# A change to a kernel

A Trainium2 kernel in raw Bass. Each change is traced through the code before it is run; then its result is given, and at the end why.

## The inputs

The reference program's inputs, by name, type and shape:

~~~text
L0_attn_x: float32 [8, 512, 128]
L0_attn_W_q: float32 [128, 128]
L0_attn_W_dkv: float32 [128, 32]
L0_attn_W_uk: float32 [32, 128]
L0_attn_W_uv: float32 [32, 128]
L0_attn_W_o: float32 [128, 128]
L0_attn_ln_gamma: float32 [32]
L0_attn_ln_beta: float32 [32]
L0_ffn_router_weight: float32 [32, 128]
L0_ffn_router_bias: float32 [32]
L0_ffn_gate_w: float32 [32, 64, 128]
L0_ffn_up_w: float32 [32, 64, 128]
L0_ffn_down_w: float32 [32, 128, 64]
L0_ffn_shared_gate_w: float32 [128, 128]
L0_ffn_shared_up_w: float32 [128, 128]
L0_ffn_shared_down_w: float32 [128, 128]
L1_attn_w_ln1: float32 [128]
L1_attn_w_ln2: float32 [128]
L1_attn_W_qkvz: float32 [128, 3072]
L1_attn_W_ba: float32 [128, 16]
L1_attn_conv_w: float32 [2048, 4]
L1_attn_dt_bias: float32 [8]
L1_attn_A_log: float32 [8]
L1_attn_gate_norm_w: float32 [128]
L1_attn_W_out: float32 [1024, 128]
L1_attn_W_router: float32 [128, 8]
L1_attn_W_gate_e: float32 [8, 128, 64]
L1_attn_W_up_e: float32 [8, 128, 64]
L1_attn_W_down_e: float32 [8, 64, 128]
L1_ffn_w_router: float32 [128, 8]
L1_ffn_w1: float32 [8, 128, 512]
L1_ffn_b1: float32 [8, 512]
L1_ffn_w2: float32 [8, 512, 128]
L1_ffn_b2: float32 [8, 128]
~~~

## The kernel

This version passes the check below. Parts that the changes do not touch are left out, as marked.

~~~python
from contextlib import ExitStack
import numpy as np
import concourse.bass as bass
from concourse import mybir
F32 = mybir.dt.float32
BF16 = mybir.dt.bfloat16
ALU = mybir.AluOpType
ACT = mybir.ActivationFunctionType
AX = mybir.AxisListType.X
P = 128
LOOPS = 8
B, S, D = 8, 512, 128
NT = S // P
# ... lines 14 to 19 left out
HK, HV = 4, 8
NQKV = 2 * HK + HV
# ... lines 22 to 34 left out
WEIGHTS = {
    "Wq": ([D, D], F32), "Wqr": ([D, D], F32), "Wdkv": ([D, LAT], F32), "Wuk": ([LAT, D], F32),
    "Wukr": ([LAT, D], F32), "Wuv": ([LAT, D], F32), "Wo": ([D, D], F32), "gam": ([LAT, 1], F32),
# ... lines 38 to 43 left out
    "ln1": ([D, 1], F32), "ln2": ([D, 1], F32), "Wqkvz": ([D, (NQKV + HV) * P], F32), "Wba": ([D, 2 * HV], F32),
    "convw": ([P, NQKV, 4], F32), "dtb": ([P, HV], F32), "alog": ([P, HV], F32), "gnw": ([P, 1], F32),
# ... lines 46 to 48 left out
    "upto": ([P, P], F32), "after": ([P, P], F32), "ones": ([P, P], F32),
    "blk": ([P, P], F32), "floor": ([P, 4 * P], F32), "pick": ([P, 2, 32], F32),
}
FIRST = ("Wq", "Wqr", "Wdkv", "Wuk", "Wukr", "Wuv", "Wo", "gam", "bet", "rw0", "rb0", "cos", "sin", "maskq", "maskt", "grank",
         "gate0", "up0", "down0", "sg", "su", "sd", "sel0", "pick")
MIDDLE = ("gate0", "up0", "down0", "sg", "su", "sd", "sel0", "pick")
LATE = ("Wqkvz", "Wba", "convw", "r1", "ge1", "ue1", "de1", "sel1", "rf", "b1", "b2", "upto", "after", "ones", "blk",
# ... lines 56 to 62 left out
    def at(self, b, n, ahead=0):
        return self.sem, b * self.per + (n + self.base + ahead * self.per)
# ... lines 65 to 74 left out
def schedule_l0():
# ... lines 76 to 94 left out
        if g:
            order.append(("pv", g - 1))
    order += [("pv", NQ - 1), ("nd",), ("attn_out",)]
    assert n == NH * NT, n
# ... lines 99 to 107 stand in the diff
        steps = []
        for _ in range(n):
            steps.append(("fh", made[0]))
            made[0] += 1
            if made[0] - made[1] > 1:
                steps.append(("fo", made[1]))
                made[1] += 1
        return steps
# ... lines 116 to 118 left out
    order = [("qkv", 0), ("taps", 0), ("gg",), ("qkv", 2), ("silu", 0), ("gc",), ("taps", 2), ("qkv", 4), ("silu", 2), ("taps", 4), ("ssq", 0)]
    order += [("qkv", 6), ("silu", 4), ("taps", 6), ("ssq", 2), ("silu", 6), ("scan", 0), ("ssq", 4), ("ssq", 6), ("stat",)]
    order += [("scan", 1), ("gam",), ("prep", 0), ("prep", 1), ("qkv", 8), ("prep", 2), ("prep", 3), ("rr",), ("qkv", 10)]
    order += [("taps", 8)] + ffn(2) + [("taps", 10)] + ffn(2) + [("silu", 8), ("qkv", 12), ("taps", 12), ("silu", 10), ("qkv", 14)]
    order += [("taps", 14), ("silu", 12), ("wfT",), ("silu", 14), ("cz", 0), ("cz", 1), ("stat2",), ("cv", 0), ("sub", 0)]
    order += ffn(5) + [("sub", 1), ("facc", 0)] + ffn(4) + [("sub", 2), ("facc", 1)] + ffn(3) + [("sub", 3), ("facc", 2)]
    order += ffn(1) + [("cz", 2), ("cz", 3)] + ffn(3) + [("facc", 3)] + ffn_rest() + [("facc", 4)]
    steps = lambda c, *sts: [("inv", c, half, st) for st in sts for half in range(2)] if c < NT else []
    order += steps(0, 0, 1, 2, 3)
    for c in range(NT):
        last = c - 1
        order += [("sw", c)] + ([("nrm2", last, 0)] if c else []) + steps(c, 4) + [("so1", c), ("kt", c)] + steps(c, 5)
        order += ([("nrm2", last, 1)] if c else []) + [("sdl", c)] + steps(c + 1, 0) + [("ss", c)]
        order += ([("ct", last)] if c else []) + steps(c + 1, 1) + [("so2", c), ("nrm0", c)] + steps(c + 1, 2) + [("nrm1", c)]
        if c < NT - 1:
            order += ([("swo", last)] if c else []) + [("cv", c + 1)] + steps(c + 1, 3)
    order += [("swo", NT - 2)]
    order += ffn(4) + [("nrm2", NT - 1, 0), ("nrm2", NT - 1, 1)] + ffn(1) + [("ct", NT - 1), ("facc", 5)] + ffn(1) + [("swo", NT - 1), ("h1",)] + ffn(3)
# ... lines 137 to 140 left out
def build(nc, x_in, w_last, out, weights, scratch, per, sizes):
# ... lines 142 to 145 left out
    with ExitStack() as ctx:
# ... lines 147 to 155 left out
        W = {n: sb("w_" + n, shape, dt) for n, (shape, dt) in WEIGHTS.items() if n not in FIRST}
        bank = [ctx.enter_context(nc.psum_tensor(f"bank{i}", [P, 512], F32)) for i in range(8)]
# ... lines 158 to 162 left out
        at = [0]
# ... lines 164 to 212 left out
        at[0] = l0_end - 10 * S
        SG = cut([2, S]); HDT = cut([2, S])
        assert at[0] <= l0_end
        at[0] = 0
# ... lines 217 to 223 left out
        sse = cut([NT, 8]); rr = cut([NT, 8]); rk2 = cut([NT, HK]); rq2 = cut([NT, HK]); rqs = cut([NT, HK]); rn = cut([NT, HK])
# ... lines 225 to 240 left out
        CV = cut([4, S])
        end = at[0]
        at[0] = here
        L64 = [cut([4, P]) for _ in range(2)]
        X = [cut([4 * P]) for _ in range(2)]
        A = [cut([4 * P]) for _ in range(2)]
# ... lines 247 to 250 left out
        SG1, HDT1, HID1 = CV, coreT.rearrange("p (u a) b -> p u (a b)", u=2), GH
        wr = lf; wt1 = wfT
        names = """x_in d_mid d_x1 d_w0 d_w1 d_gs d_gr d_n d_blk d_xs d_xt d_xu a_xr g_init weights_a weights_m weights_b setup_v setup_a out_ready out_dma
            v_link v_tlink v_flink v_var g_rstd v_xn p_xnT a_xnT p_q p_lat v_q v_k v_lat p_latT v_latT p_k p_v a_v
            v_lvar g_lrstd a_lexp v_lsfc v_w0 p_w0T v_w96 v_qs3 v_ks3 d_scrq d_scrk d_q d_k
# ... lines 256 to 262 stand in the diff
            p_gate1 p_up1 p_wb1 a_sg1 v_hid1 p_down1 p_fh a_gh p_fo v_fo v_mid v_link1""".split()
        s = {n: sig(n) for n in names}
        reuse = [n for n in names if n[:2] in ("p_", "a_", "v_", "g_") and n != "g_init"]
        s.update({n: sig(n, reuse[i] if i < len(reuse) else None) for i, n in enumerate(late_names)})
        L0, L1 = schedule_l0(), schedule_l1()
        ticks = []
        def wait_alone(engine, sem, value):
            engine.wait_ge(sem, value)
            engine.tensor_tensor(tick[:, len(ticks) % 96:len(ticks) % 96 + 1], nhalf[:, 0:1], nhalf[:, 0:1], ALU.add)
# ... lines 272 to 288 left out
        def _(sp_):
# ... lines 290 to 300 left out
            def scratch_in(b, k):
                if k:
                    sp_.wait_ge(*s["p_score"].at(b, 12 * NQ))
                for name, scr, dst, kinds in (("q", scrq, QS, QSPLIT), ("k", scrk, KS, KSPLIT)):
                    if name == "k":
                        sp_.wait_ge(*s["d_scrk"].at(b, 32, k))
                    for hh in range(2):
                        for t, kind in enumerate(kinds):
# ... lines 309 to 314 left out
            with sp_.Fori(0, LOOPS) as b:
# ... lines 316 to 318 left out
                for half, landed in enumerate(("d_m", "d_m2")):
# ... lines 320 to 335 left out
            with sp_.Fori(0, LOOPS) as b:
# ... lines 337 to 352 left out
                for pair in range(2):
                    sp_.wait_ge(*s["v_prep"].at(b, 4 * pair + 4))
                    for k in range(NB):
                        for src, offset, count in blocks(NTr, k, [(pair, 1)]):
                            sp_.dma_start(scratch_blocks(scrn, offset, count), src).then_inc(*s["d_n"].up16)
# ... lines 358 to 364 left out
                for k in range(NB):
                    for dst, offset, count in blocks(XT, k, [(0, 1)]):
                        sp_.dma_start(dst, scratch_blocks(scrx, offset, count)).then_inc(*s["d_xt"].up16)
                for k in range(NB):
                    for dst, offset, count in blocks(XT, k, [(1, 1)]):
                        sp_.dma_start(dst, scratch_blocks(scrx, offset, count)).then_inc(*s["d_xu"].up16)
# ... lines 371 to 380 left out
        def _(pe):
# ... lines 382 to 429 left out
            with pe.Fori(0, LOOPS) as b:
                met = {}
                def need(name, n):
                    if met.get(name, 0) < n:
                        pe.wait_ge(*s[name].at(b, n))
                        met[name] = n
                def after(name, n, i):
                    need(name, n)
                    return bank[i]
# ... lines 439 to 504 left out
                def pv(g):
# ... lines 506 to 508 left out
                    bk = after(*(("v_os", g) if g else ("v_hid", PR0)), 6)
# ... lines 510 to 517 left out
                def nd():
                    need("a_p", 12 * NQ)
                    for i in (1, 0):
                        for g in range(NQ):
                            need("v_os", g + 1)
# ... lines 523 to 532 left out
                steps = {"gu": gu, "wbd": wbd, "max": smax, "maxrows": maxrows, "exp": score, "pv": pv, "nd": nd,
                         "attn_out": attn_out, "fT": later(fT), "fq": later(fq), "flat": later(flat), "flatT": later(flatT),
                         "fk": later(fk), "fv": later(fv), "fw": later(fw)}
                for step in L0:
                    steps.get(step[0], nothing)(*step[1:])
# ... lines 538 to 546 left out
            def gr(b, k):
# ... lines 548 to 550 left out
                last.then_inc(*s["p_rf"].up)
            def gzT(b, k):
                pe.wait_ge(*s["v_lm"].at(b, 1, k))
# ... lines 554 to 563 left out
            with pe.Fori(0, LOOPS) as b:
                met = {}
                def need(name, n):
                    if met.get(name, 0) < n:
                        pe.wait_ge(*s[name].at(b, n))
                        met[name] = n
                def after(name, n, i):
                    need(name, n)
                    return bank[i]
                pe.wait_ge(*s["v_hid1"].at(b, 0))
# ... lines 574 to 580 stand in the diff
                    pe.wait_ge(*s["v_g"].at(b, 1))
                    bk = bank[0]
                    g2 = gg.rearrange("p a b -> p (a b)")
                    mm(bk[:, 0:32], W["upto"][:], g2, start=True, stop=True)
                    mm(bk[:, 32:64], W["after"][:], g2, start=True, stop=True)
                    mm(bk[:, 64:96], W["ones"][:], g2, start=True, stop=True)
                    tr(bk[0:32, 128:256], g2).then_inc(*s["p_gc"].up)
                def wfT_():
                    pe.wait_ge(*s["v_wf"].at(b, 1))
                    bk = after("v_prep", 2 * NT, 0)
                    for t in range(NT):
                        last = tr(bk[0:EF, t * P:(t + 1) * P], wf[:, t, :])
                    last.then_inc(*s["p_wfT"].up)
                def ssq(m0):
                    for m in (m0, m0 + 1):
                        pe.wait_ge(*s["a_sq"].at(b, m + 1))
# ... lines 597 to 599 left out
                        last.then_inc(*s["p_ss"].up)
                def prep(c):
                    cs = slice(c * P, (c + 1) * P)
                    for i in range(2):
                        bk = after(*(("v_prep", 2 * c - 1 + i) if c else (("a_eG", 1), ("v_sse", 1))[i]), i)
                        if c == 0 and i == 0:
                            need("a_qkv", 2 * HK)
# ... lines 607 to 610 left out
                        last.then_inc(*s["p_kk"].up)
                def cz(c):
                    for i in range(2):
                        bk = after(*(("a_sz", 2 * c - 1 + i) if c else (("v_wfT", 1), ("v_prep", 2 * NT))[i]), i)
                        w = (NQKV + 4 * i) * P
                        mm(bk[:, :], zT[:, c * P:(c + 1) * P], W["Wqkvz"][:, w:w + 4 * P], start=True, stop=True
                           ).then_inc(*s["p_z"].up)
                def cv(c):
# ... lines 619 to 625 stand in the diff
                def inv(c, half, st):
                    a, v, up = f"a_inv{half}", f"v_inv{half}", s[f"p_inv{half}"]
                    a0, v0 = INV_A * c, INV_V * c
                    hs = [4 * half + j for j in range(4)]
                    c4 = [slice(j * P, (j + 1) * P) for j in range(4)]
                    q4 = [slice(j * 64, (j + 1) * 64) for j in range(4)]
# ... lines 632 to 638 stand in the diff
                        need("g_L", 2 * c + half + 1)
                        need(a, a0 + 1)
                        for j, h in enumerate(hs):
                            last = mm(bk[:, c4[j]], L64[half][:, j, :], X[half][:, c4[j]], start=True, stop=True)
                    elif st == 2:
                        need(a, a0 + 2)
                        for j, h in enumerate(hs):
                            last = mm(bk[:, c4[j]], A[half][:, c4[j]], XT[:, c, h, :], start=True, stop=True)
                    elif st == 3:
                        need(v, v0 + 2)
                        for j, h in enumerate(hs):
                            last = tr(bk[:, c4[j]], XT[:, c, h, :])
                    elif st == 4:
                        need(a, a0 + 3)
                        for j, h in enumerate(hs):
                            last = mm(bk[:, q4[j]], NTr[0:64, c, h, :], X[half][0:64, q4[j]], start=True, stop=True,
                                      tile_position=(0, 0))
                    else:
                        need(a, a0 + 4)
                        for j, h in enumerate(hs):
                            last = mm(bk[:, q4[j]], A[half][64:P, j * 64:j * 64 + P], XT[64:P, c, h, 64:P], start=True, stop=True,
                                      tile_position=(64, 0))
                    last.then_inc(*up.up)
                def sw(c):
                    if c:
                        for i in range(2):
                            bk = after("v_S", 2 * (c - 1) + i + 1, i)
# ... lines 666 to 669 left out
                def so1(c):
                    if c:
                        for i in range(2):
                            bk = after("a_vb", 2 * c + i + 1, 4 + i)
# ... lines 674 to 677 left out
                def kt(c):
                    if c < NT - 1:
                        bk = after(*(("a_gh", 20), ("v_kd", 2), ("a_ct", 2))[c], 7)
# ... lines 681 to 683 left out
                def sdl(c):
                    rhs = R if c else vb
                    for i in range(2):
                        if c == 0:
                            need("a_vb", i + 1)
                        need(f"v_inv{i}", INV_V * (c + 1))
                        bk = after(*(("v_R", 2 * (c - 1) + i + 1) if c else ("a_sz", 2 * NT - 1 + i)), i)
# ... lines 691 to 694 left out
                def ss(c):
                    if c < NT - 1:
                        for i in range(2):
                            need("v_kd", 2 * c + i + 1)
                            bk = after("a_u", 2 * c + i + 1, i)
# ... lines 700 to 703 left out
                def so2(c):
                    for i in range(2):
                        need("a_u", 2 * c + i + 1)
                        bk = after(*(("a_o1", 2 * (c - 1) + i + 1) if c else ("a_vb", i + 1)), 4 + i)
# ... lines 708 to 711 left out
                def ct(c):
                    for i in range(2):
                        pe.wait_ge(*s["v_core"].at(b, 2 * c + i + 1))
                        if i:
                            need("v_kd", 2 * min(c + 2, NT - 1))
                        bk = bank[7] if i else after(*(("v_h", c) if c else ("v_fo", 20)), 6)
# ... lines 718 to 726 left out
                def ffn_hid(f):
# ... lines 728 to 730 left out
                    elif f == 20:
                        need("v_inv0", INV_V * NT)
                    else:
                        need("a_gh", f)
                    if k == 0:
                        pe.wait_ge(*s[f"d_w{e % 2}"].at(b, 16 * (e // 2 + 1)))
                    mm(bank[HBANK[e]][:, :], wring[:, e % 2, k * P:(k + 1) * P], xn1T, start=True, stop=True
                       ).then_inc(*s["p_fh"].up)
                def ffn_out(f):
# ... lines 740 to 746 stand in the diff
                                  wring[:, e % 2, FC * P + k * D:FC * P + (k + 1) * D],
                                  start=(k == 0 and t == 0), stop=(k == FC - 1), skip_group_check=True)
                    last.then_inc(*s["p_fo"].up)
                def h2():
                    bk = after("a_u", 2 * NT - 1, 0)
# ... lines 752 to 755 left out
                def h4():
                    pe.wait_ge(*s["v_hT"].at(b, 1))
                    bk = after("a_u", 2 * NT, 1)
# ... lines 759 to 761 left out
                    need("a_ct", 2 * NT)
# ... lines 763 to 765 left out
                def h5():
                    pe.wait_ge(*s["v_w1r"].at(b, 1))
                    bk = after("v_hT", 1, 0)
# ... lines 769 to 777 left out
                def moe1(p):
                    bk = after(*((("v_lm1", 1), ("a_gh", EF * FC))[p] if p < 2 else ("a_sg1", p - 1)), 1 + p % 2)
                    mm(bk[:, :], W["ge1"][:, p, :], hT, start=True, stop=True).then_inc(*s["p_gate1"].up)
                    bk = after(*((("v_fo", 28), ("v_fo", 32))[p] if p < 2 else ("v_hid1", 2 * p - 3)), 5 - 2 * (p % 2))
# ... lines 782 to 784 left out
                    bk = after(*((("v_o", 2 * NT - 1), ("v_h", NT))[p] if p < 2 else ("v_hid1", 2 * p - 2)), 4 + 2 * (p % 2))
# ... lines 786 to 788 left out
                steps = {"qkv": qkv, "ssq": ssq, "prep": prep, "cz": cz, "cv": cv, "inv": inv, "fh": ffn_hid, "fo": ffn_out, "sw": sw, "kt": kt, "ct": ct,
                         "so1": so1, "sdl": sdl, "so2": so2, "ss": ss, "swo": swo, "h2": h2, "h4": h4, "h5": h5, "moe1": moe1,
# ... lines 791 to 793 left out
                for step in L1:
                    steps.get(step[0], nothing)(*step[1:])
        @block.scalar
        def _(act):
            fn = nc.scalar.activation
# ... lines 799 to 802 left out
            fn(neg_a[:, :], W["alog"][:], ACT.Exp).then_inc(s["setup_a"].sem, 1)
            act.wait_ge(s["setup_v"].sem, 2)
            def fT(b, k):
                act.wait_ge(*s["p_xnT"].at(b, 1, k))
                fn(xnT, bank[4][:, :], ACT.Copy).then_inc(*s["a_xnT"].up)
            def flatT(b, k):
                act.wait_ge(*s["v_lat"].at(b, 1, k))
                fn(sc0.rearrange("p a b -> p (a b)"), bank[5][:, 128:256], ACT.Exp, scale=-1.0).then_inc(*s["a_lexp"].up)
            ahead_of_loop(fT, flatT)
            with act.Fori(0, LOOPS) as b:
                act.wait_ge(*s["v_x1"].at(b, 0))
                fn(xr[:, :, :], x[:, :, :], ACT.Copy).then_inc(*s["a_xr"].up)
# ... lines 815 to 817 left out
                fn(V32[:, :, :, 0:HD], bank[5][:, :].rearrange("p (t h d) -> p t h d", t=NT, h=NH), ACT.Copy
                   ).then_inc(*s["a_v"].up)
                def gu(p):
# ... lines 821 to 823 left out
                    fn(SG[:, p % 2, :], bank[1][:, :], ACT.Silu).then_inc(*s["a_sg"].up)
                def expo(g, i):
# ... lines 826 to 831 left out
                    fn(PT[:, slot, col:col + w], bank[SBANK[n % 4]][:, 0:w], ACT.Exp, scale=float(HD) ** -0.5).then_inc(*s["a_p"].up)
                steps = {"gu": gu, "exp": expo, "fT": lambda: fT(b, 1), "flatT": lambda: flatT(b, 1)}
                for step in L0:
                    steps.get(step[0], nothing)(*step[1:])
            act.wait_ge(s["weights_b"].sem, 16 * len(LATE))
            act.wait_ge(*s["v_x1"].at(LOOPS, 0))
            def gT(b, k):
                act.wait_ge(*s["p_xn1T"].at(b, 1, k))
                fn(xn1T, bank[0][:, :], ACT.Copy).then_inc(*s["a_xn1T"].up)
            def gend(b, k):
                act.wait_ge(*s["v_lm"].at(b, 1, k))
                fn(lf, lf, ACT.Exp).then_inc(*s["a_fe"].up)
                act.wait_ge(*s["p_ba"].at(b, 1, k))
                fn(ba, bank[0][:, 0:64].rearrange("p (t n) -> p t n", t=NT), ACT.Exp, scale=-1.0).then_inc(*s["a_eb"].up)
                act.wait_ge(*s["v_ab"].at(b, 1, k))
                fn(sp, sp, ACT.Exp, scale=-1.0).then_inc(*s["a_eab"].up)
                act.wait_ge(*s["a_eab"].at(b, 1, k))
                fn(sp, sp, ACT.Ln, bias=1.0).then_inc(*s["a_sp"].up)
            ahead_of_loop(gT, gend)
            with act.Fori(0, LOOPS) as b:
                act.wait_ge(*s["v_hid1"].at(b, 0))
                def qkv(m0):
                    for m in (m0, m0 + 1):
                        act.wait_ge(*s["p_qkv"].at(b, m + 1))
                        if m >= 4:
                            act.wait_ge(*s["a_qkv"].at(b, m - 3))
                        fn(CV[:, m % 4, :], bank[2 + m % 4][:, :], ACT.Copy, scale=W["convw"][:, m, 3:4]
# ... lines 859 to 865 stand in the diff
                        act.wait_ge(*s["a_qkv"].at(b, m + 1))
                        if m >= 2:
                            act.wait_ge(*s["p_ss"].at(b, m - 1))
                        fn(SQ[:, m % 2, :], qkT[:, m, :], ACT.Square).then_inc(*s["a_sq"].up)
                def gam():
                    act.wait_ge(*s["v_gT"].at(b, 1))
                    fn(eG.rearrange("p a b c -> p (a b c)"), bank[0][:, 0:96], ACT.Exp).then_inc(*s["a_eG"].up)
                    for i in range(2 * NT):
                        act.wait_ge(*s["v_scan"].at(b, i + 1))
                        fn(Gam[:, i, :], Gam[:, i, :], ACT.Exp).then_inc(*s["a_gam"].up)
                def cz(c):
                    if c == 2:
                        act.wait_ge(*s["d_xs"].at(b, 16))
                    for i in range(2):
                        act.wait_ge(*s["p_z"].at(b, 2 * c + i + 1))
                        fn(sz(c)[:, 4 * i:4 * i + 4, :].rearrange("p a b -> p (a b)"), bank[i][:, :], ACT.Silu
                           ).then_inc(*s["a_sz"].up)
                def cv(c):
                    if c == 0:
                        act.wait_ge(*s["v_st"].at(b, 2))
# ... lines 886 to 889 left out
                    for i in range(2):
                        act.wait_ge(*s["p_vt"].at(b, 2 * c + i + 1))
                        for kh in range(2):
                            last = fn(vb[:, 4 * i + 2 * kh:4 * i + 2 * kh + 2, :].rearrange("p a b -> p (a b)"),
                                      bank[4 + i][:, kh * 2 * P:(kh + 1) * 2 * P], ACT.Copy,
                                      scale=rn[:, c, 2 * i + kh:2 * i + kh + 1])
                        last.then_inc(*s["a_vb"].up)
                def inv(c, half, st):
                    p0, up, bk = INV_P * c, s[f"a_inv{half}"], bank[2 + half]
                    quad = bk[:, :].rearrange("p (a b) -> p a b", a=4)[0:64, :, 0:64]
                    todo = {0: (X[half], bk[:, :]), 1: (A[half], bk[:, :]),
                            3: (X[half][0:64, 0:256].rearrange("p (a b) -> p a b", a=4), quad),
                            4: (A[half][64:P, 0:256], bk[64:P, 0:256])}
                    if st in todo:
                        act.wait_ge(*s[f"p_inv{half}"].at(b, p0 + st + 1))
                        fn(*todo[st], ACT.Copy).then_inc(*up.up)
                def so1(c):
                    if c:
                        for i in range(2):
                            act.wait_ge(*s["p_o1"].at(b, 2 * (c - 1) + i + 1))
                            for j in range(4):
                                h = 4 * i + j
                                last = fn(o1s[:, h, :], bank[4 + i][:, j * P:(j + 1) * P], ACT.Copy,
                                          scale=eG[:, 0, c, h:h + 1])
                            last.then_inc(*s["a_o1"].up)
                def sdl(c):
                    if c:
                        act.wait_ge(*s["p_o2"].at(b, 2 * c))
                    for i in range(2):
                        act.wait_ge(*s["p_dl"].at(b, 2 * c + i + 1))
                        fn(u[:, 4 * i:4 * i + 4, :].rearrange("p a b -> p (a b)"), bank[i][:, :], ACT.Copy
                           ).then_inc(*s["a_u"].up)
                def ct(c):
                    if c:
                        act.wait_ge(*s["p_wout"].at(b, c))
                    for i in range(2):
                        act.wait_ge(*s["p_ct"].at(b, 2 * c + i + 1))
                        fn(coreT[:, 4 * i:4 * i + 4, :].rearrange("p a b -> p (a b)"), bank[6 + i][:, :], ACT.Copy
                           ).then_inc(*s["a_ct"].up)
                def ffn(f):
# ... lines 930 to 934 left out
                    fn(GH[:, f % 2, :], bank[HBANK[f // FC]][:, :], ACT.Gelu_apprx_tanh, bias=W["b1"][:, f:f + 1]
                       ).then_inc(*s["a_gh"].up)
                def h4():
                    act.wait_ge(*s["v_lm1"].at(b, 1))
                    fn(lf, lf, ACT.Exp).then_inc(*s["a_fe1"].up)
                def moe1(p):
                    act.wait_ge(*s["p_gate1"].at(b, p + 1))
                    if p >= 2:
                        act.wait_ge(*s["v_hid1"].at(b, 2 * (p - 2) + 1))
                    fn(SG1[:, p % 2, :], bank[1 + p % 2][:, :], ACT.Silu).then_inc(*s["a_sg1"].up)
                steps = {"qkv": qkv, "silu": silu, "gam": gam, "cz": cz, "cv": cv, "inv": inv, "so1": so1, "sdl": sdl,
                         "ct": ct, "fh": ffn, "h4": h4, "moe1": moe1, "gT": lambda: gT(b, 1), "gend": lambda: gend(b, 1)}
                for step in L1:
                    steps.get(step[0], nothing)(*step[1:])
        @block.gpsimd
        def _(pool):
            tt = nc.gpsimd.tensor_tensor
            pool.wait_ge(s["setup_v"].sem, 2)
# ... lines 953 to 958 left out
            def powers(b, k):
                pool.wait_ge(*s["v_var"].at(b, 1, k))
                tt(rstd[:, :], var4[:, :], nhalf[:, 0:NT], ALU.pow).then_inc(*s["g_rstd"].up)
                pool.wait_ge(*s["v_lvar"].at(b, 1, k))
                tt(rstd2, var42, nhalf[:, 0:NT], ALU.pow).then_inc(*s["g_lrstd"].up)
# ... lines 964 to 968 left out
            def gn(b, k):
                pool.wait_ge(*s["v_var1"].at(b, 1, k))
                tt(rstd[:, :], var4[:, :], nhalf[:, 0:NT], ALU.pow).then_inc(*s["g_rstd1"].up)
            def gx(b, k):
                pool.wait_ge(*s["v_ms1"].at(b, 1, k))
# ... lines 974 to 979 stand in the diff
                       ).then_inc(*s["g_rr"].up)
                def gam():
                    pool.wait_ge(*s["v_st"].at(b, 1))
                    for i in range(2 * NT):
                        pool.wait_ge(*s["a_gam"].at(b, i + 1))
                        g4 = Gam[:, i, :].rearrange("p (a b) -> p a b", a=4)
                        scale = nlam[:, i // 2, 4 * (i % 2):4 * (i % 2) + 4].unsqueeze(2).broadcast_to((P, 4, P))
                        tt(g4, g4, scale, ALU.mult).then_inc(*s["g_gam"].up)
                def inv(c, half, st):
# ... lines 989 to 995 stand in the diff
                        tt(L64[half], NTr[:, c, 4 * half:4 * half + 4, :], W["blk"][:].unsqueeze(1).broadcast_to((P, 4, P)),
                           ALU.mult).then_inc(*s["g_L"].up)
                def nrm0(c):
                    if c:
                        pool.wait_ge(*s["p_ct"].at(b, 2 * c))
                    for i in range(2):
                        pool.wait_ge(*s["v_o"].at(b, 2 * c + i + 1))
                        part = oo[:, 4 * i:4 * i + 4, :]
                        tt(core[:, 4 * i:4 * i + 4, :], part, part, ALU.mult).then_inc(*s["g_so"].up)
                def nrm1(c):
                    pool.wait_ge(*s["v_sr"].at(b, c + 1))
                    tt(rc8, so8, nhalf[:, 0:8], ALU.pow).then_inc(*s["g_rc"].up)
# ... lines 1008 to 1014 stand in the diff
        @block.vector
        def _(dve):
            v = nc.vector
            for buf, value in ((W96, 0.0), (W96b, 0.0), (nhalf, -0.5), (top4, PAD), (top2, PAD),
# ... lines 1019 to 1025 left out
            v.tensor_scalar(W["ln1"][:], W["ln1"][:], 1.0, None, ALU.add)
            v.tensor_scalar(W["ln2"][:], W["ln2"][:], 1.0, None, ALU.add)
            v.tensor_scalar(W["Wout"][:], W["Wout"][:], W["gnw"][:, 0:1], None, ALU.mult).then_inc(s["setup_v"].sem, 1)
            dve.wait_ge(s["setup_v"].sem, 2)
            def norm_stats(link, src, st, m, out4, eps):
# ... lines 1031 to 1036 left out
                return v.tensor_scalar(out4, m[:, :, 1], eps, None, ALU.add)
# ... lines 1038 to 1057 left out
            def chain(name, b, k):
                def link(ins, alone=False):
                    ins.then_inc(*s[name].up)
# ... lines 1061 to 1072 left out
            def fq(b, k):
# ... lines 1074 to 1076 left out
                v.tensor_tensor(qf, qf, qf2, ALU.add).then_inc(*s["v_q"].up)
# ... lines 1078 to 1091 left out
                v.tensor_scalar(latT, bank[4][0:LAT, :], W["gam"][:, 0:1], W["bet"][:, 0:1], ALU.mult, ALU.add
                                ).then_inc(*s["v_latT"].up)
# ... lines 1094 to 1098 left out
            def fk(b, k):
# ... lines 1100 to 1103 left out
                v.tensor_tensor(kf, kf, kf2, ALU.add).then_inc(*s["v_k"].up)
                dve.wait_ge(*s["v_k"].at(b, 1, k))
                split3(link, kf, kf2, ks3).then_inc(*s["v_ks3"].up)
            def froute(b, k):
# ... lines 1108 to 1116 left out
                own = g3.unsqueeze(3).broadcast_to((P, NT, G0, G0))
# ... lines 1118 to 1143 left out
            def dve_steps(b, k):
# ... lines 1145 to 1161 left out
                def smax(n):
# ... lines 1163 to 1166 left out
                    v.tensor_tensor_reduce(bk[:, 0:w], bk[:, 0:w], W["maskq"][:, S - w:S], 1.0, PAD,
                                           ALU.add, ALU.max, mx[:, col:col + 1]).then_inc(*s["v_max"].up)
# ... lines 1169 to 1197 left out
            def first_part(b, k):
                steps = dve_steps(b, k)
                for step in L0[:turn]:
                    steps.get(step[0], nothing)(*step[1:])
            def second_part(b, k):
                steps = dve_steps(b, k)
# ... lines 1204 to 1216 left out
            def ms(link, src, ready):
                for t in range(NT):
                    last = v.tensor_tensor_reduce(junk[:, t, :], src[:, t, :], src[:, t, :], 1.0, 0.0, ALU.mult, ALU.add,
                                                  ssq[:, t:t + 1])
                link(last)
                v.tensor_scalar(ssq, ssq, 1.0 / D, EPS1, ALU.mult, ALU.add).then_inc(*s[ready].up)
# ... lines 1223 to 1226 left out
            def softmax_end(link):
                link(v.tensor_reduce(red4, lf, AX, ALU.add))
# ... lines 1229 to 1232 left out
            def gn(b, k):
                dve.wait_ge(*s["d_x1"].at(b, 16 + 16 * k))
                norm_stats(chain("v_glink", b, k), x1, stats, mv, var4[:, :], EPS0).then_inc(*s["v_var1"].up)
            def gx(b, k):
# ... lines 1237 to 1241 left out
                ms(chain("v_glink", b, k), xn1, "v_ms1")
# ... lines 1243 to 1246 left out
            def gr(b, k):
                dve.wait_ge(*s["p_rf"].at(b, 1, k))
                softmax_shift(chain("v_glink", b, k), bank[0][:, 0:NT * EF].rearrange("p (t n) -> p t n", t=NT), "v_lm")
# ... lines 1250 to 1252 left out
            def gend(b, k):
                link = chain("v_glink", b, k)
                dve.wait_ge(*s["a_eb"].at(b, 1, k))
                ps = bank[0][:, 0:64].rearrange("p (t n) -> p t n", t=NT)
                link(v.tensor_tensor(aab, ps[:, :, HV:2 * HV], W["dtb"][:].unsqueeze(1).broadcast_to((P, NT, HV)), ALU.add))
                link(v.tensor_scalar(sp, aab, -1.0, None, ALU.mult))
                v.tensor_tensor(sp, sp, aab, ALU.max).then_inc(*s["v_ab"].up)
                link(v.tensor_scalar(beta, ba[:, :, 0:HV], 1.0, None, ALU.add))
                v.reciprocal(beta, beta)
                v.tensor_scalar(aab, aab, 0.0, None, ALU.max)
                dve.wait_ge(*s["a_fe"].at(b, 1, k))
                softmax_end(link)
                v.tensor_tensor(wf, pad8[:, :, 0:EF], mrf[:, :, 0:EF], ALU.mult).then_inc(*s["v_wf"].up)
            ahead_of_loop(gn, gx, gz, gr, gzT, gend)
            with dve.Fori(0, LOOPS) as b:
                link = chain("v_link1", b, 0)
                def gc():
                    dve.wait_ge(*s["a_sp"].at(b, 1))
                    link(v.tensor_tensor(aab, aab, sp, ALU.add))
                    v.tensor_tensor(gg, aab, neg_a[:, :].unsqueeze(1).broadcast_to((P, NT, HV)), ALU.mult
                                    ).then_inc(*s["v_g"].up)
                def gcT():
                    dve.wait_ge(*s["p_gc"].at(b, 1))
                    v.tensor_copy(gT[:, 1:P], bank[0][0:NT * HV, 129:256]).then_inc(*s["v_gT"].up)
                def wfT_():
# ... lines 1278 to 1289 stand in the diff
                                                         op0=ALU.mult, op1=ALU.add)
                            ins.then_inc(*(s["v_tap"] if k < 3 else s["v_cv"]).up)
                pairs = lambda a: a.unsqueeze(2).broadcast_to((P, HK, 2))
                v8 = lambda a: a.rearrange("p (k r) -> p k r", r=2)
                def scan(half):
                    dve.wait_ge(*s["d_gr"].at(b, 16 * NT))
                    for i in range(NT * half, NT * half + NT):
                        v.tensor_tensor_scan(Gam[:, i, :], Gam[:, i, :], W["floor"][:], 0.0, ALU.add, ALU.max
                                             ).then_inc(*s["v_scan"].up)
                def stat():
                    dve.wait_ge(*s["p_ss"].at(b, 2 * HK))
                    v.tensor_scalar(sse.rearrange("p a b -> p (a b)"), bank[1][:, 0:8 * NT], EPS1, None, ALU.add
                                    ).then_inc(*s["v_sse"].up)
                    dve.wait_ge(*s["v_sse"].at(b, 1))
# ... lines 1304 to 1307 left out
                    v.scalar_tensor_tensor(out=b4(nlam), in0=rk2b, scalar=-1.0, in1=b4(beta), op0=ALU.mult, op1=ALU.mult
                                           ).then_inc(*s["v_st"].up)
                def stat2():
                    dve.wait_ge(*s["v_st"].at(b, 1))
# ... lines 1312 to 1314 left out
                    dve.wait_ge(*s["g_rr"].at(b, 1))
                    v.tensor_scalar(rqs, rr[:, :, 0:HK], float(P) ** -0.5, None, ALU.mult)
                    v.tensor_tensor(rn, sse[:, :, HK:2 * HK], rr[:, :, HK:2 * HK], ALU.mult).then_inc(*s["v_st"].up)
                def prep(c):
                    for i in range(2):
                        dve.wait_ge(*s["p_kk"].at(b, 2 * c + i + 1))
                        dve.wait_ge(*s["g_gam"].at(b, 2 * c + i + 1))
# ... lines 1322 to 1326 left out
                        last.then_inc(*s["v_prep"].up)
                def sub(i):
# ... lines 1329 to 1332 left out
                    for k in range(*SUBS[i]):
# ... lines 1334 to 1337 left out
                        last = v.tensor_tensor(Xs[:, 0:n, n:BS], Xs[:, 0:n, n:BS], pr, ALU.add)
# ... lines 1339 to 1342 left out
                def inv(c, half, st):
# ... lines 1344 to 1389 left out
                def so2(c):
                    for i in range(2):
                        dve.wait_ge(*s["p_o2"].at(b, 2 * c + i + 1))
                        dst = oo[:, 4 * i:4 * i + 4, :].rearrange("p a b -> p (a b)")
                        if c:
                            dve.wait_ge(*s["a_o1"].at(b, 2 * (c - 1) + i + 1))
                            v.tensor_tensor(dst, o1s[:, 4 * i:4 * i + 4, :].rearrange("p a b -> p (a b)"),
                                            bank[4 + i][:, :], ALU.subtract).then_inc(*s["v_o"].up)
                        else:
                            v.tensor_scalar(dst, bank[4 + i][:, :], -1.0, None, ALU.mult).then_inc(*s["v_o"].up)
                def nrm1(c):
# ... lines 1401 to 1406 left out
                    v.tensor_scalar(so8, so8, 1.0 / (P * P), EPS1, ALU.mult, ALU.add).then_inc(*s["v_sr"].up)
# ... lines 1408 to 1419 left out
                def swo(c):
                    dve.wait_ge(*s["p_wout"].at(b, c + 1))
                    v.tensor_tensor(zz[:, c, :], xn1[:, c, :], bank[6][:, 0:P], ALU.add).then_inc(*s["v_h"].up)
                def accumulate(e):
                    dve.wait_ge(*s["p_fo"].at(b, FC * e + FC))
                    dve.wait_ge(*(s["v_fo"].at(b, 4 * e) if e else s["out_dma"].at(b, 0)))
                    if e > 5:
                        dve.wait_ge(*s["v_mid"].at(b, 1))
                    for t in range(NT):
                        ps = bank[OBANK[e]][:, t * P:(t + 1) * P]
                        if e == 0:
                            v.tensor_scalar(facc[:, t, :], ps, wf[:, t, 0:1], None, ALU.mult).then_inc(*s["v_fo"].up)
                        else:
                            v.scalar_tensor_tensor(out=facc[:, t, :], in0=ps, scalar=wf[:, t, e:e + 1],
                                                   in1=facc[:, t, :], op0=ALU.mult, op1=ALU.add).then_inc(*s["v_fo"].up)
                def h1():
                    dve.wait_ge(*s["v_h"].at(b, NT))
                    link(v.tensor_tensor(x1[:, :, :], x1[:, :, :], zz, ALU.add))
                    dve.wait_ge(*s["v_fo"].at(b, 24))
                    v.tensor_tensor(facc, facc, x1[:, :, :], ALU.add).then_inc(*s["v_mid"].up)
# ... lines 1440 to 1476 left out
                def moe1_last():
                    dve.wait_ge(*s["p_down1"].at(b, PR1))
                    dve.wait_ge(*s["v_fo"].at(b, 4 * EF))
                    v.tensor_tensor(facc, facc, bank[7][:, :].rearrange("p (t d) -> p t d", t=NT), ALU.add
                                    ).then_inc(*s["out_ready"].up)
                steps = {"taps": taps, "gg": gc, "gc": gcT, "wfT": wfT_, "scan": scan, "stat": stat, "stat2": stat2, "prep": prep,
# ... lines 1483 to 1490 left out
INV_P, INV_V, INV_A = 6, 3, 4
def constants():
    c = {}
    d = np.arange(P) % HD
    half = HD // 2
    inv = (1.0 / 10000.0 ** (np.arange(half, dtype=np.float32) / half)).astype(np.float32)
# ... lines 1497 to 1584 left out
~~~

## The check

Each version is built for the chip and then run in the instruction-level simulator with its race detector on. The run must end, and the outputs must be finite and agree with the reference within bounds. A version can fail by a data race, a semaphore race, a deadlock, NaN or inf, wrong values, a read of memory that it has not written, or a refusal by the build. The simulator fills memory that was never written with NaN and refuses most reads of bytes that still belong to an earlier tile.

## Change 1, to the kernel above

~~~diff
--- before.py
+++ after.py
@@ -99,9 +99,12 @@
     return order
 BS = 32
 NB = P // BS
+POOLED = (9, 11, 13)
 SUBS = ((0, 6), (6, 12), (12, 20), (20, 31))
 HBANK = (7, 7, 7, 7, 7, 2, 2, 2)
 OBANK = (6, 3, 6, 3, 6, 3, 5, 3)
+def convolved(m):
+    return ("g_cv", POOLED.index(m) + 1) if m in POOLED else ("v_cv", m + 1 - sum(p < m for p in POOLED))
 def schedule_l1():
     made = [0, 0]
     def ffn(n):
@@ -256,7 +259,7 @@
             p_gate p_up p_wb a_sg v_t v_hid p_down p_max v_max v_nm p_mT v_nmt v_nm3 d_scrm d_m d_m2
             p_score a_p p_o v_os p_nd v_att p_acc v_x1""".split()
         late_names = """v_var1 g_rstd1 v_xn1 v_ms1 g_rz v_z p_xn1T a_xn1T p_zT v_zT p_ba a_eb v_ab a_eab a_sp v_g p_gc a_eG v_gT
-            p_rf v_lm a_fe v_wf v_glink p_wfT v_wfT p_qkv a_cv v_tap v_cv a_qkv a_sq p_ss v_sse g_rr v_st v_scan a_gam g_gam p_kk v_prep
+            p_rf v_lm a_fe v_wf v_glink p_wfT v_wfT p_qkv a_cv v_tap g_tap v_cv g_cv a_qkv a_sq p_ss v_sse g_rr v_st v_scan a_gam g_gam p_kk v_prep
             v_sub p_z a_sz p_vt a_vb p_inv0 p_inv1 v_inv0 v_inv1 a_inv0 a_inv1 g_L
             p_w v_R p_o1 a_o1 p_kt v_kd p_dl a_u p_o2 v_o p_s v_S g_so v_so v_sr g_rc v_core p_ct a_ct p_wout
             v_h v_ms2 g_rz2 v_h2 p_hT v_hT p_r1 v_lm1 a_fe1 v_w1r p_w1T v_w96b
@@ -574,7 +577,7 @@
                 pe.wait_ge(*s["v_zT"].at(b, 1))
                 def qkv(m0):
                     for m in (m0, m0 + 1):
-                        bk = after("v_cv", m - 3, 2 + m % 4) if m >= 4 else bank[2 + m % 4]
+                        bk = after(*convolved(m - 4), 2 + m % 4) if m >= 4 else bank[2 + m % 4]
                         mm(bk[:, :], W["Wqkvz"][:, m * P:(m + 1) * P], zT, start=True, stop=True
                            ).then_inc(*s["p_qkv"].up)
                 def gc():
@@ -619,7 +622,7 @@
                     if c == 0:
                         need("a_qkv", NQKV)
                     for i in range(2):
-                        bk = after(*(("v_o", 2 * c - 1 + i) if c else ("v_cv", NQKV - 1 + i)), 4 + i)
+                        bk = after(*(("v_o", 2 * c - 1 + i) if c else convolved(NQKV - 2 + i)), 4 + i)
                         for h in range(4):
                             last = tr(bk[:, h * P:(h + 1) * P], vT[:, 4 * i + h, c * P:(c + 1) * P])
                         last.then_inc(*s["p_vt"].up)
@@ -632,7 +635,7 @@
                     bk = bank[2 + half]
                     if st == 0:
                         need("d_xt" if c < 2 else "d_xu", 16 * NB)
-                        need(*((v, v0) if c else (("v_cv", NQKV), ("v_fo", 16))[half]))
+                        need(*((v, v0) if c else (convolved(NQKV - 1), ("v_fo", 16))[half]))
                         for j, h in enumerate(hs):
                             last = tr(bk[:, c4[j]], XT[:, c, h, :])
                     elif st == 1:
@@ -740,7 +743,7 @@
                     e, k = f // FC, f % FC
                     pe.wait_ge(*s["a_gh"].at(b, f + 1))
                     if k == 0 and e:
-                        need(*{1: ("v_cv", NQKV), 5: ("v_inv1", INV_V * NT), 6: ("v_o", 2 * NT), 7: ("v_fo", 24)
+                        need(*{1: convolved(NQKV - 3), 5: ("v_inv1", INV_V * NT), 6: ("v_o", 2 * NT), 7: ("v_fo", 24)
                                }.get(e, ("v_fo", 4 * (e - 1))))
                     for t in range(NT):
                         last = mm(bank[OBANK[e]][:, t * P:(t + 1) * P], GH[:, f % 2, t * P:(t + 1) * P],
@@ -859,7 +862,8 @@
                            ).then_inc(*s["a_cv"].up)
                 def silu(m0):
                     for m in (m0, m0 + 1):
-                        act.wait_ge(*s["v_cv"].at(b, m + 1))
+                        done, count = convolved(m)
+                        act.wait_ge(*s[done].at(b, count))
                         dst = qkT[:, m, :] if m < 2 * HK else vT[:, m - 2 * HK, :]
                         fn(dst, CV[:, m % 4, :], ACT.Silu).then_inc(*s["a_qkv"].up)
                     for m in (m0, m0 + 1) if m0 < 2 * HK else ():
@@ -974,6 +978,20 @@
                 tt(rz, ssq, nhalf[:, 0:NT], ALU.pow).then_inc(*s["g_rz"].up)
             ahead_of_loop(gn, gx)
             with pool.Fori(0, LOOPS) as b:
+                def taps(m0):
+                    for m in (m0, m0 + 1):
+                        if m not in POOLED:
+                            continue
+                        cv = CV[:, m % 4, :]
+                        for k in (1, 2, 3):
+                            if k == 1:
+                                pool.wait_ge(*s["a_cv"].at(b, m + 1))
+                            else:
+                                pool.wait_ge(*s["g_tap"].at(b, 2 * POOLED.index(m) + k - 1))
+                            ins = nc.gpsimd.scalar_tensor_tensor(out=cv[:, k:S], in0=bank[2 + m % 4][:, 0:S - k],
+                                                                 scalar=W["convw"][:, m, 3 - k:4 - k], in1=cv[:, k:S],
+                                                                 op0=ALU.mult, op1=ALU.add)
+                            ins.then_inc(*(s["g_tap"] if k < 3 else s["g_cv"]).up)
                 def rr_():
                     pool.wait_ge(*s["v_sse"].at(b, 1))
                     tt(rr.rearrange("p a b -> p (a b)"), sse.rearrange("p a b -> p (a b)"), nhalf[:, 0:32], ALU.pow
@@ -989,7 +1007,7 @@
                     if st == 0:
                         pool.wait_ge(*s["v_prep"].at(b, 2 * c + half + 1))
                         if c == 0:
-                            pool.wait_ge(*s["v_cv"].at(b, NQKV))
+                            pool.wait_ge(*s["v_cv"].at(b, NQKV - len(POOLED)))
                             pool.wait_ge(*s["a_qkv"].at(b, NQKV))
                         else:
                             pool.wait_ge(*s[f"p_inv{half}"].at(b, INV_P * (c - 1) + 2))
@@ -1008,7 +1026,7 @@
                 def h1():
                     pool.wait_ge(*s["v_ms2"].at(b, 1))
                     tt(rz, ssq, nhalf[:, 0:NT], ALU.pow).then_inc(*s["g_rz2"].up)
-                steps = {"rr": rr_, "gam": gam, "inv": inv, "nrm0": nrm0, "nrm1": nrm1, "h1": h1,
+                steps = {"rr": rr_, "taps": taps, "gam": gam, "inv": inv, "nrm0": nrm0, "nrm1": nrm1, "h1": h1,
                          "gn": lambda: gn(b, 1), "gx": lambda: gx(b, 1)}
                 for step in L1:
                     steps.get(step[0], nothing)(*step[1:])
@@ -1278,12 +1296,13 @@
                     dve.wait_ge(*s["p_wfT"].at(b, 1))
                     v.tensor_copy(wfT, bank[0][0:EF, :]).then_inc(*s["v_wfT"].up)
                 def taps(m0):
+                    ms_ = [m for m in (m0, m0 + 1) if m not in POOLED]
                     for k in (1, 2, 3):
-                        for m in (m0, m0 + 1):
+                        for m in ms_:
                             if k == 1:
                                 dve.wait_ge(*s["a_cv"].at(b, m + 1))
                             else:
-                                dve.wait_ge(*s["v_tap"].at(b, 2 * m0 + 2 * (k - 2) + m - m0 + 1))
+                                dve.wait_ge(*s["v_tap"].at(b, s["v_tap"].n - len(ms_) + 1))
                             cv = CV[:, m % 4, :]
                             ins = v.scalar_tensor_tensor(out=cv[:, k:S], in0=bank[2 + m % 4][:, 0:S - k],
                                                          scalar=W["convw"][:, m, 3 - k:4 - k], in1=cv[:, k:S],
~~~

### Trace

1. The diff, hunk by hunk.
- Hunk 1 adds `POOLED = (9, 11, 13)` and `convolved(m)`, which maps channel m to a semaphore name and count.
- Hunk 2 adds `g_tap` and `g_cv` to `late_names`, which shifts the index into `reuse` of every later name.
- Hunk 3: PE `qkv` waits on `convolved(m - 4)` before writing `bank[2 + m % 4]`.
- Hunk 4: PE `cv` at c = 0 waits on `convolved(14 + i)` for banks 4 and 5.
- Hunk 5: PE `inv` at c = 0, half 0, waits on `convolved(15)` for bank 2.
- Hunk 6: PE `ffn_out` at e = 1 waits on `convolved(13)` for `OBANK[1]` = bank 3.
- Hunk 7: ACT `silu` waits on `convolved(m)` before reading `CV[:, m % 4, :]`.
- Hunk 8 adds a GpSimd `taps`: `scalar_tensor_tensor` on `CV`, `bank[2 + m % 4]` and `W["convw"]`, with `a_cv`, `g_tap`, `g_cv`.
- Hunk 9: Pool `inv` waits on `v_cv` at `NQKV - len(POOLED)`.
- Hunk 10 registers `"taps"` in the Pool step table.
- Hunk 11: DVE `taps` skips pooled channels and computes its `v_tap` wait from `s["v_tap"].n`.

2. `convolved` by hand, with NQKV = 2·4 + 8 = 16. Channels 0 to 8 give `v_cv` 1 to 9. Channel 9 gives `g_cv` 1. Channel 10 gives `v_cv` 11 − 1 = 10. Channel 11 gives `g_cv` 2. Channel 12 gives `v_cv` 13 − 2 = 11. Channel 13 gives `g_cv` 3. Channel 14 gives `v_cv` 15 − 3 = 12, and channel 15 gives 13. DVE now closes 13 channels per trip in rising order, so these counts match its increments at k = 3.

3. Is the new Pool step emitted at all? The Pool loop runs `steps.get(step[0], nothing)(*step[1:])` over `L1`, and the table now holds `"taps": taps`. For m0 = 0, 2, 4, 6 both channels reach `continue`. `("taps", 8)` covers m = 8, skipped, and m = 9, pooled. `("taps", 10)` emits m = 11, `("taps", 12)` emits m = 13, and `("taps", 14)` emits nothing. Nine GpSimd instructions stand in each loop body, the first for m = 9, k = 1.

4. Operands of that first instruction. The output and `in1` are `cv[:, 1:512]` with `cv = CV[:, 1, :]`, cut from the kernel's working area and written by ACT in `qkv`. The scalar is `W["convw"][:, 9, 2:3]`, an SBUF weight. The input is `in0=bank[2 + m % 4][:, 0:S - k]`, which is `bank[3][:, 0:511]`. The banks are declared by `bank = [ctx.enter_context(nc.psum_tensor(f"bank{i}", [P, 512], F32)) for i in range(8)]`, so `in0` lies in PSUM. Can `nc.gpsimd` read it? The Trainium skill, page "PSUM — Partial Sum Buffer", states that GpSimd has neither a read nor a write port to PSUM, and that a GpSimd instruction with a PSUM operand fails the compiler back end's verifier. For m = 11 the input is bank 5 and for m = 13 it is bank 3, both PSUM too. The access pattern is static, and no line copies the bank to SBUF for Pool: the only SBUF copy is ACT's scaled `fn(CV[:, m % 4, :], bank[2 + m % 4][:, :], ACT.Copy, scale=...)`, which is the accumulator and not the tap input. On VectorE the same operands are legal, one PSUM tensor input and one SBUF input. On GpSimd they are illegal, and the fault is met at the build, before any schedule exists.

5. Pool waits, supposing the operand were accepted. At k = 1 the wait is `a_cv` ≥ m + 1, so 10 for m = 9, which follows ACT's read of bank 3 and its write of `CV[:, 1, :]`. At k = 2 and 3 the wait is `g_tap` ≥ 2·index + k − 1: 1 and 2 for m = 9, 3 and 4 for m = 11, 5 and 6 for m = 13. Each channel increments `g_tap` twice, so each tap waits for the one before it. The chain is closed by that `pool.wait_ge`.

6. DVE `v_tap` waits. If `.n` is the number of increments traced so far in the trip, then for m0 = 0: k = 1 leaves n = 2; k = 2, m = 0 waits 2 − 2 + 1 = 1; m = 1 sees n = 3 and waits 2; k = 3 sees n = 4 for both channels and waits 3 for m = 0 and also 3 for m = 1, since k = 3 increments `v_cv` and not `v_tap`. The old formula gave m = 1, k = 3: 0 + 2 + 1 + 1 = 4. The new count 3 covers only the k = 2 tap of m = 0. The k = 3 tap of m = 1 reads `cv[:, 3:S]`, written by its k = 2 tap, whose increment is number 4. One DVE instruction stands between the two, the k = 3 tap of m = 0, but no semaphore orders them, so a same-engine read after write is possible on every two-channel step. With one channel, as at m0 = 8, the wait is n itself and is exact. The definition of `.n` is in lines left out, so this finding stays conditional.

7. PE bank reuse. `qkv` for m = 13 writes bank 3 after `convolved(9)` = `g_cv` 1; m = 15 writes bank 5 after `g_cv` 2; m = 12 and 14 wait on `v_cv` 9 and 10 for channels 8 and 10. Each names the previous reader of its bank. `cv` at c = 0 takes bank 4 after `v_cv` 12 (channel 14, later on DVE than channel 14's predecessor 10 in that bank) and bank 5 after `v_cv` 13 (channel 15 = 2 + 3 = bank 5; channel 14 = bank 4). `inv` takes bank 2, last read by channel 12, covered by `v_cv` 13 ≥ 11. `ffn_out` at e = 1 takes bank 3, last read by channel 13, now `g_cv` 3. All four are ordered.

8. ACT `silu` waits on the finishing semaphore of its own channel, from step 2. Pool `inv` at c = 0 waits `v_cv` ≥ 13 and `a_qkv` ≥ 16 before writing `L64`; the second wait covers every `silu` read of `CV`, which follows every tap, pooled or not.

9. Pool order for a cycle. `("taps", 8)` comes after `gam` and `rr` in `L1`; its `a_cv` 10 needs PE `qkv` 8, which needs `v_cv` 5 and 6 from earlier DVE steps. `("taps", 12)` needs `a_cv` 14, hence `g_cv` 1, issued earlier on Pool. No printed wait points backwards.

10. Semaphore reuse. The two new names move later entries along `reuse`, and names past `len(reuse)` get `None`. How `sig` sets `base` and `per` for a reused semaphore is left out, and nothing printed decides it.

11. Weighing. The PSUM input on GpSimd in step 4 is certain and independent of timing, and it is met while the kernel is built. The short `v_tap` wait of step 6 is a possible data race that could show only in a simulator run, which comes after the build. The forecast is a refusal by the build at `nc.gpsimd.scalar_tensor_tensor` with `in0=bank[2 + m % 4][:, 0:S - k]`.

Verdict before the run: the build refuses it (chance of passing: 2 in 100).

### Result

The version was refused by the build.

~~~text
ValueError: I-3043: Engine Pool is invalid for TensorScalarPtr instruction. Must be DVE. A scalar_tensor_tensor runs only on the Vector engine (DVE), and the compiler refuses the program. Use nc.vector.scalar_tensor_tensor
  line 1587, in kernel: build(nc, *program(nc), {}, per)
  line 953, in build: @block.gpsimd
  line 1032, in _: steps.get(step[0], nothing)(*step[1:])
  line 991, in taps: ins = nc.gpsimd.scalar_tensor_tensor(out=cv[:, k:S], in0=bank[2 + m % 4][:, 0:S - k],
~~~

## Trying a fix

Step 4 found the illegal Pool instruction. I-3043 stops the first `nc.gpsimd.scalar_tensor_tensor` (line 991) by opcode; its PSUM `in0` would be illegal as well. Pool therefore needs `tt` multiply and add over an SBUF copy. Step 6's short `v_tap` wait needs mending too.

~~~diff
--- before.py
+++ after.py
@@ -859,4 +859,8 @@
                         if m >= 4:
                             act.wait_ge(*s["a_qkv"].at(b, m - 3))
+                        if m in POOLED:
+                            if m == POOLED[0]:
+                                act.wait_ge(*s["v_prep"].at(b, 2 * NT))
+                            fn(vT[:, m - 2 * HK, :], bank[2 + m % 4][:, :], ACT.Copy)
                         fn(CV[:, m % 4, :], bank[2 + m % 4][:, :], ACT.Copy, scale=W["convw"][:, m, 3:4]
                            ).then_inc(*s["a_cv"].up)
@@ -984,12 +988,17 @@
                             continue
                         cv = CV[:, m % 4, :]
+                        i = POOLED.index(m)
                         for k in (1, 2, 3):
                             if k == 1:
                                 pool.wait_ge(*s["a_cv"].at(b, m + 1))
+                                if i:
+                                    pool.wait_ge(*s["g_cv"].at(b, i))
                             else:
-                                pool.wait_ge(*s["g_tap"].at(b, 2 * POOLED.index(m) + k - 1))
-                            ins = nc.gpsimd.scalar_tensor_tensor(out=cv[:, k:S], in0=bank[2 + m % 4][:, 0:S - k],
-                                                                 scalar=W["convw"][:, m, 3 - k:4 - k], in1=cv[:, k:S],
-                                                                 op0=ALU.mult, op1=ALU.add)
+                                pool.wait_ge(*s["g_tap"].at(b, 5 * i + 2 * k - 2))
+                            prod = vT[:, HV - 1, 0:S - k]
+                            tt(prod, vT[:, m - 2 * HK, 0:S - k], W["convw"][:, m, 3 - k:4 - k].broadcast_to((P, S - k)),
+                               ALU.mult).then_inc(*s["g_tap"].up)
+                            pool.wait_ge(*s["g_tap"].at(b, 5 * i + 2 * k - 1))
+                            ins = tt(cv[:, k:S], cv[:, k:S], prod, ALU.add)
                             ins.then_inc(*(s["g_tap"] if k < 3 else s["g_cv"]).up)
                 def rr_():
@@ -1303,5 +1312,6 @@
                                 dve.wait_ge(*s["a_cv"].at(b, m + 1))
                             else:
-                                dve.wait_ge(*s["v_tap"].at(b, s["v_tap"].n - len(ms_) + 1))
+                                before = 2 * sum(p not in POOLED for p in range(m0))
+                                dve.wait_ge(*s["v_tap"].at(b, before + len(ms_) * (k - 2) + ms_.index(m) + 1))
                             cv = CV[:, m % 4, :]
                             ins = v.scalar_tensor_tensor(out=cv[:, k:S], in0=bank[2 + m % 4][:, 0:S - k],
~~~

ACT copies raw channels into their own unused `vT` slots before `a_cv`; slot 7 holds Pool's product until `silu` writes it after `g_cv` 3. Five `g_tap` increments per channel order each multiply and add. The `v_prep` wait guards a possible alias of `vT`. The explicit `v_tap` count closes the DVE race. Risks are the left-out layout and dtype of `vT`, and left-out waits on `v_cv`; likely neither bites. Chance of passing: 72 in 100.

The patched version passed the check.

The run confirms that the build accepts Pool's multiply and add and that the outputs agree; it was not run on a chip. The patch cures the fault and keeps three channels on Pool, at the price of three unscaled ACT copies and of two Pool instructions in place of one for each tap. The declaration of `vT` is left out, so that its slots can hold the raw channels and the product rests on the run and not on printed lines. The `v_prep` wait guards an alias guessed from left-out lines and may be more order than needed. The DVE race that the `v_tap` hunk is said to close is only supposed, because `.n` is left out. No hunk was tested alone.

## Why change 1 failed

The deciding rule comes from the build's message: `scalar_tensor_tensor` runs only on the Vector engine. Before the change every tap was issued through `v = nc.vector`, where one PSUM tensor input is also allowed. A second rule, from the Trainium skill, page "PSUM — Partial Sum Buffer", bars GpSimd from any bank operand; that refusal was not run.

On a chip. The build refuses this version, so no program exists and nothing reaches a chip.

The trace in hindsight. The right outcome came by a wrong cause. Step 4 decided it and found the right call, but steps 4 and 11 blamed "the PSUM input on GpSimd", while the message refuses the instruction itself on Pool. The trace never asked whether GpSimd runs `scalar_tensor_tensor`.

Step 6 rested on the left-out `.n`. If that counts the increments traced so far, as the step supposes, k = 3 for m = 1 waits for 4 − 2 + 1 = 3 where 4 is needed. That possible race was not run. The patched version counts 0 + 2 + 1 + 1 = 4 without `.n`. Step 10 rested on the left-out `sig` and stays unsettled for this version.

To carry over. When an instruction is moved from VectorE to GpSimd, check first that GpSimd runs that instruction at all, since `scalar_tensor_tensor` is refused there, and then check separately that no operand lies in PSUM.
